# A change to a kernel

A Trainium2 kernel in Tile for eight cores. Each change is traced through the code before it is run; then its result is given, and at the end why.

## The inputs

From the reference program:

~~~python
kernel_name = 'mk_adj_ffn_d1_adj_r2_82391d'
~~~

The reference program's inputs, by name, type and shape, before any split over the cores:

~~~text
x: bfloat16 [3327, 256]
adj: bfloat16 [3327, 3327]
L0_gnn_weight: bfloat16 [256, 256]
L0_gnn_bias: bfloat16 [256]
L0_ffn_gate_w: bfloat16 [8, 256]
L0_ffn_w1: bfloat16 [8, 768, 256]
L0_ffn_w3: bfloat16 [8, 768, 256]
L0_ffn_w2: bfloat16 [8, 256, 768]
L0_ffn_sw1: bfloat16 [1536, 256]
L0_ffn_sw3: bfloat16 [1536, 256]
L0_ffn_sw2: bfloat16 [256, 1536]
~~~

## The kernel

This version passes the check below.

~~~python
import contextlib
from concourse import bass, mybir
from concourse.libnrt import PhysicalAddress, get_dma_mask_from_physical, physical_to_logical_core_id
BF = mybir.dt.bfloat16
F32 = mybir.dt.float32
ACT = mybir.ActivationFunctionType
OP = mybir.AluOpType
AX = mybir.AxisListType
ENG = mybir.EngineType
NODE = 128
N = 3327
D = 256
NT = 26
ROWS = 416
TP = 104
NJ = 4
HR = 208
E = 8
CAP = 128
EPS = 1e-5
def input_shard_spec():
    ex = (("core_a", "core_b", "hbm"), None, None)
    return {
        "L0_ffn_w1": ex,
        "L0_ffn_w3": ex,
        "L0_ffn_w2": ex,
        "L0_ffn_sw1": (("core_b", "hbm"), "core_a"),
        "L0_ffn_sw3": (("core_b", "hbm"), "core_a"),
        "L0_ffn_sw2": ("core_a", ("core_b", "hbm")),
    }
def kernel(tc, ins, outs):
    nc = tc.nc
    groups = [list(range(8))]
    x, adj, out = ins["x"], ins["adj"], outs[0]
    with contextlib.ExitStack() as st_, contextlib.ExitStack() as st_g, contextlib.ExitStack() as st_c:
        cst = st_.enter_context(tc.sbuf_pool(name="const", bufs=1))
        wp = st_.enter_context(tc.sbuf_pool(name="wts", bufs=1))
        wk = st_.enter_context(tc.sbuf_pool(name="work", bufs=1))
        pp = st_.enter_context(tc.psum_pool(name="ps", bufs=1))
        gk = st_g.enter_context(tc.sbuf_pool(name="gnn", bufs=1))
        st_.enter_context(tc.manual_schedule())
        def bank(shape, dt=F32, nm="ps"):
            return pp.tile(shape, dt, name=nm, tag="ps", bufs=6)
        def bank2(shape, dt=F32, nm="acc"):
            return pp.tile(shape, dt, name=nm, tag="acc", bufs=2)
        xt = gk.tile([128, NT, D], BF, name="xt")
        an = gk.tile([TP, NJ, N], BF, name="an")
        w1r = gk.tile([128, 6, D], BF, name="w1r")
        w3r = gk.tile([128, 6, D], BF, name="w3r")
        w2r = wk.tile([128, 2, 768], BF, name="w2r")
        s1r = gk.tile([128, 3, 128], BF, name="s1r")
        s3r = gk.tile([128, 3, 128], BF, name="s3r")
        s2r = gk.tile([128, 384], BF, name="s2r")
        xo = wk.tile([TP, NJ, D], BF, name="xo")
        gw = cst.tile([E, D], BF, name="gw")
        wg = cst.tile([128, 2, D], BF, name="wg")
        bg = cst.tile([TP, D], BF, name="bg")
        ln_chunks = [(g, min(g + 4, NT)) for g in range(0, NT, 4)]
        def load_x(eng, a, b):
            eng.dma_start(out=xt[:, a:b, :], in_=x[a * 128:b * 128, :].rearrange("(t p) d -> p t d", p=128))
        load_x(nc.scalar, 0, 4)
        load_x(nc.scalar, 4, 8)
        pid = nc.sync.partition_id()
        start = nc.s_assert_within(pid * ROWS - pid // 7, 0, N - ROWS, skip_runtime_bounds_check_because="the core index is in range(8)")
        arows = adj[bass.ds(start, ROWS), :].rearrange("(j p) k -> p j k", p=TP)
        def load_adj(h, a, b):
            nc.sync.dma_start(out=an[:, 2 * h:2 * h + 2, a:b], in_=arows[:, 2 * h:2 * h + 2, a:b])
        load_adj(0, 0, 1024)
        load_x(nc.sync, 8, 14)
        load_adj(0, 1024, 2048)
        load_x(nc.sync, 14, 20)
        load_adj(0, 2048, N)
        load_x(nc.sync, 20, 25)
        nc.sync.dma_start(out=s1r[:], in_=ins["L0_ffn_sw1"].rearrange("(p j) d -> p j d", j=3))
        nc.sync.dma_start(out=s3r[:], in_=ins["L0_ffn_sw3"].rearrange("(p j) d -> p j d", j=3))
        nc.sync.dma_start(out=s2r[:], in_=ins["L0_ffn_sw2"][:, :])
        load_adj(1, 0, 1664)
        load_adj(1, 1664, N)
        nc.sync.dma_start(out=xo[:], in_=x[bass.ds(start, ROWS), :].rearrange("(j p) d -> p j d", p=TP))
        nc.sync.dma_start(out=w1r[:], in_=ins["L0_ffn_w1"].rearrange("o (p j) d -> p (o j) d", j=6))
        nc.sync.dma_start(out=w3r[:], in_=ins["L0_ffn_w3"].rearrange("o (p j) d -> p (o j) d", j=6))
        nc.sync.dma_start(out=w2r[:], in_=ins["L0_ffn_w2"].rearrange("o (k p) h -> p (o k) h", p=128))
        ident = cst.tile([128, 128], BF, name="ident")
        nc.gpsimd.memset(ident[:], 1.0)
        nc.gpsimd.affine_select(out=ident[:], in_=ident[:], compare_op=OP.is_equal, fill=0.0, base=0, pattern=[[-1, 128]], channel_multiplier=1)
        nc.gpsimd.dma_start(out=xt[:127, 25, :], in_=x[25 * 128:N, :])
        nc.gpsimd.dma_start(out=wg[:], in_=ins["L0_gnn_weight"].rearrange("(k p) f -> p k f", p=128))
        nc.gpsimd.dma_start(out=bg[:], in_=ins["L0_gnn_bias"][:].unsqueeze(0).to_broadcast([TP, D]))
        nc.gpsimd.dma_start(out=gw[:], in_=ins["L0_ffn_gate_w"][:, :])
        warm = bank([128, 8, 128], BF, "warm")
        for i in range(44):
            nc.tensor.transpose(warm[:, i % 8, :], ident[:], ident[:])
        ones = cst.tile([TP, TP], BF, name="ones")
        nc.gpsimd.memset(ones[:], 1.0)
        tri = cst.tile([TP, TP], BF, name="tri")
        nc.gpsimd.affine_select(out=tri[:], in_=ones[:], compare_op=OP.is_gt, fill=0.0, base=0, pattern=[[1, TP]], channel_multiplier=-1)
        slotb = cst.tile([TP, CAP], BF, name="slotb")
        nc.gpsimd.iota(slotb[:], pattern=[[1, CAP]], base=1, channel_multiplier=0, allow_small_or_imprecise_dtypes=True)
        io8 = cst.tile([TP, E], F32, name="io8")
        nc.gpsimd.iota(io8[:], pattern=[[1, E]], base=0, channel_multiplier=0, allow_small_or_imprecise_dtypes=True)
        tkb = cst.tile([128, ROWS], BF, name="tkb")
        nc.gpsimd.iota(tkb[:], pattern=[[1, ROWS]], base=-2 * TP, channel_multiplier=0, allow_small_or_imprecise_dtypes=True)
        wr = wk.tile([TP, NJ, E, 2], BF, name="wr")
        nc.gpsimd.iota(wr[:, :, :, 1], pattern=[[TP, NJ], [0, E]], base=-2 * TP, channel_multiplier=1, allow_small_or_imprecise_dtypes=True)
        epsc = cst.tile([128, 1], F32, name="epsc")
        nc.vector.memset(epsc[:], EPS)
        mvx = wk.tile([128, NT, 2], F32, name="mvx")
        nc.vector.memset(mvx[:, 25, :], 1.0)
        swT = wp.tile([128, 9, 128], BF, name="swT")
        exT = wp.tile([128, 36, 128], BF, name="exT")
        shw = wp.tile([128, 8, 9, 128], BF, name="shw")
        exA = [wp.tile([128, 8, 12, 128], BF, name=f"exA{i}") for i in range(2)]
        exB = wp.tile([128, 8, 12, 128], BF, name="exB")
        cc = st_c.enter_context(tc.collective(replica_groups=groups, shared_outs=[shw[:], exA[0][:], exA[1][:], exB[:]], sems=4))
        def exchange(i, dst, src):
            inc = cc.remote_dma_broadcast_einops(
                dst.rearrange("p r b f -> p r (b f)"), src.rearrange("p b f -> p (b f)"),
                remote_sem=cc.sems[i], repeat="R p f -> S p R f")
            cc.wait_inc(cc.sems[i], inc, acquire=[dst[:]])
        stx = wk.tile([128, NT, 6], F32, name="stx")
        rsx = wk.tile([128, NT], F32, name="rsx")
        nbx = wk.tile([128, NT], F32, name="nbx")
        kp = [128] * 25 + [127]
        how = ["papp", "papp", "papp", "papp", "papp", "pavv", "va"]
        def ln_stats(t):
            nc.vector.bn_stats(stx[:kp[t], t, :], xt[:kp[t], t, :])
            if t:
                ln_aggr(t - 1)
        def ln_aggr(t):
            nc.vector.bn_aggr(mvx[:kp[t], t, :], stx[:kp[t], t, :])
        def ln_sqrt(c):
            a, b = ln_chunks[c]
            nc.scalar.activation(rsx[:, a:b], mvx[:, a:b, 1], ACT.Sqrt, bias=epsc[:])
        def ln_scale(c):
            a, b = ln_chunks[c]
            nc.vector.reciprocal(rsx[:, a:b], rsx[:, a:b])
            nc.vector.scalar_tensor_tensor(nbx[:, a:b], mvx[:, a:b, 0], -1.0, rsx[:, a:b], OP.mult, OP.mult)
        def ln_apply(c, which):
            a, b = ln_chunks[c]
            for t in range(a, b):
                w = how[c][t - a]
                if w not in which:
                    continue
                p = kp[t]
                v, r, n = xt[:p, t, :], rsx[:p, t:t + 1], nbx[:p, t:t + 1]
                if w == "p":
                    nc.gpsimd.tensor_scalar(v, v, r, n, OP.mult, OP.add)
                elif w == "a":
                    nc.scalar.activation(v, v, ACT.Identity, bias=n, scale=r)
                else:
                    nc.vector.tensor_scalar(v, v, r, n, OP.mult, OP.add)
        G = [list(range(g, min(g + 4, NT))) for g in range(0, NT, 4)]
        zp = [pp.tile([128, 2, HR], F32, name=f"z{h}", tag="acc", bufs=2) for h in range(2)]
        tps, aTs = {}, {}
        def four(tp, n=4):
            return tp.rearrange("p a b -> p (a b)")[:, :n * HR].rearrange("p (u i) -> p u i", u=n)
        def T(h, g):
            tps[h, g] = tv = four(bank([128, 8, 128], BF, "tp"))
            for u, t in enumerate(G[g]):
                for j in range(2):
                    nc.tensor.transpose(tv[:kp[t], u, j * TP:(j + 1) * TP], an[:, 2 * h + j, t * 128:t * 128 + kp[t]], ident[:TP, :TP])
        def V(h, g, cp=None):
            cp = cp or nc.scalar.copy
            tv = tps.pop((h, g))
            aTs[h, g] = aT = gk.tile([128, 4, HR], BF, name="aT", tag="aT", bufs=10)
            if G[g][-1] == 25:
                cp(aT[:, 0, :], tv[:, 0, :])
                cp(aT[:127, 1, :], tv[:127, 1, :])
            else:
                cp(aT[:], tv)
        def Z(h, g):
            aT = aTs.pop((h, g))
            for u, t in enumerate(G[g]):
                for k in range(2):
                    nc.tensor.matmul(zp[h][:, k, :], lhsT=xt[:kp[t], t, k * 128:(k + 1) * 128], rhs=aT[:kp[t], u, :], start=(t == 0 and k == 0), stop=(t == NT - 1), skip_group_check=True)
        def transposes(dst, srcs, cp, bank=bank):
            tp = bank([128, 8, 128], BF, "tp")
            for i, s in enumerate(srcs):
                nc.tensor.transpose(tp[:, i, :], s, ident[:])
            cp(dst, tp[:, :len(srcs), :])
        x1 = wk.tile([TP, NJ, D], F32, name="x1")
        x1n = wk.tile([TP, NJ, D], BF, name="x1n")
        xT = wk.tile([128, 2, ROWS], BF, name="xT")
        s2 = wk.tile([TP, NJ, 6], F32, name="s2")
        mv = wk.tile([TP, NJ, 2], F32, name="mv")
        rs = wk.tile([TP, NJ], F32, name="rs")
        lg = wk.tile([TP, NJ, E], F32, name="lg")
        zTs, gps = {}, {}
        def z_out(h):
            zTs[h] = zT = wk.tile([128, 2, HR], BF, name="zT", tag="zT", bufs=2)
            nc.vector.tensor_copy(zT[:], zp[h][:])
        def zw(h):
            zT = zTs[h]
            gps[h] = gp = bank([128, 2, D], F32, "gp")
            for u in range(2):
                for k in range(2):
                    nc.tensor.matmul(gp[:TP, u, :], lhsT=zT[:, k, u * TP:(u + 1) * TP], rhs=wg[:, k, :], start=(k == 0), stop=(k == 1))
        def x1_stats(h):
            js = (2 * h, 2 * h + 1)
            for j in js:
                nc.vector.tensor_tensor(x1[:, j, :], gps[h][:TP, j - 2 * h, :], x1[:, j, :], OP.add)
            for j in js:
                nc.vector.bn_stats(s2[:, j, :], x1[:, j, :])
            for j in js:
                nc.vector.bn_aggr(mv[:, j, :], s2[:, j, :])
        def x1_norm(h):
            js = slice(2 * h, 2 * h + 2)
            nc.scalar.activation(rs[:, js], mv[:, js, 1], ACT.Sqrt, bias=epsc[:TP, :])
            nc.vector.reciprocal(rs[:, js], rs[:, js])
            for j in (2 * h, 2 * h + 1):
                nc.vector.tensor_scalar(x1n[:, j, :], x1[:, j, :], mv[:, j, 0:1], rs[:, j:j + 1], OP.subtract, OP.mult)
        def x1_T(h):
            tv = four((bank2 if h else bank)([128, 8, 128], BF, "tp"), 2)
            for k in range(2):
                for j in range(2):
                    nc.tensor.transpose(tv[:, k, j * TP:(j + 1) * TP], x1n[:, 2 * h + j, k * 128:(k + 1) * 128], ident[:TP, :TP])
            nc.vector.tensor_copy(xT[:, :, h * HR:(h + 1) * HR], tv)
        def gate(h):
            lps = (bank2 if h else bank)([128, 512], F32, "lps")
            for j in (2 * h, 2 * h + 1):
                for k in range(2):
                    nc.tensor.matmul(lps[:TP, j * E:(j + 1) * E], lhsT=xT[:, k, j * TP:(j + 1) * TP], rhs=gT[:, k, :], start=(k == 0), stop=(k == 1))
            js = slice(2 * h, 2 * h + 2)
            nc.vector.tensor_copy(lg[:, js, :], lps[:TP, 2 * h * E:(2 * h + 2) * E].rearrange("p (j e) -> p j e", j=2))
        mx = wk.tile([TP, NJ, 8], F32, name="mx")
        ix = wk.tile([TP, NJ, 8], mybir.dt.uint32, name="ix")
        def top2(h):
            for j in (2 * h, 2 * h + 1):
                nc.vector.max(mx[:, j, :], lg[:, j, :])
                nc.vector.max_index(ix[:, j, :], mx[:, j, :], lg[:, j, :])
        src = [w[:, hh * 3 + c, k * 128:(k + 1) * 128] for hh in range(2) for w in (w1r, w3r) for c in range(3) for k in range(2)]
        src += [w2r[:, k, j::6] for j in range(6) for k in range(2)]
        def own_T(g, cp=None):
            transposes(exT[:, 8 * g:min(8 * g + 8, 36), :], src[8 * g:8 * g + 8], cp or nc.scalar.copy, bank2)
            if g == 1:
                exchange(1, exA[0], exT[:, 0:12, :])
            elif g == 2:
                exchange(2, exA[1], exT[:, 12:24, :])
            elif g == 4:
                exchange(3, exB, exT[:, 24:36, :])
        def stats(a, b):
            for t in range(a, b):
                ln_stats(t)
        vcp = nc.vector.tensor_copy
        stats(0, 7)
        ln_sqrt(0)
        ln_scale(0)
        T(0, 0); T(0, 1)
        V(0, 0)
        ln_apply(0, "pa")
        stats(7, 11)
        ln_sqrt(1)
        V(0, 1)
        Z(0, 0)
        ln_scale(1)
        ln_apply(1, "pa")
        T(0, 2); T(0, 3)
        V(0, 2)
        Z(0, 1)
        stats(11, 15)
        ln_sqrt(2)
        ln_scale(2)
        ln_apply(2, "pa")
        V(0, 3)
        T(0, 4); T(0, 5)
        Z(0, 2)
        stats(15, 19)
        ln_sqrt(3)
        V(0, 4)
        ln_scale(3)
        ln_apply(3, "pa")
        T(0, 6)
        Z(0, 3)
        stats(19, 23)
        ln_sqrt(4)
        V(0, 5)
        ln_scale(4)
        ln_apply(4, "pa")
        stats(23, 26)
        ln_aggr(25)
        ln_sqrt(5)
        ln_sqrt(6)
        V(0, 6)
        ln_scale(5)
        ln_scale(6)
        ln_apply(5, "pav")
        ln_apply(6, "av")
        for j in range(NJ):
            nc.gpsimd.tensor_tensor(x1[:, j, :], xo[:, j, :], bg[:], OP.add)
        stp = [s1r[:, j, :] for j in range(3)] + [s3r[:, j, :] for j in range(3)] + [s2r[:, j::3] for j in range(3)]
        transposes(swT[:, 0:8, :], stp[0:8], vcp)
        tp = bank([128, 8, 128], BF, "tp")
        nc.tensor.transpose(tp[:, 0, :], stp[8], ident[:])
        gT = cst.tile([128, 2, E], BF, name="gT")
        for k in range(2):
            nc.tensor.transpose(tp[:, 1 + k, :E], gw[:, k * 128:(k + 1) * 128], ident[:E, :E])
        vcp(swT[:, 8, :], tp[:, 0, :])
        vcp(gT[:], tp[:, 1:3, :E])
        exchange(0, shw, swT)
        T(1, 0)
        V(1, 0)
        Z(0, 4)
        T(1, 1)
        V(1, 1, vcp)
        Z(0, 5)
        T(1, 2)
        V(1, 2)
        Z(0, 6)
        z_out(0)
        Z(1, 0)
        zw(0)
        x1_stats(0)
        T(1, 3)
        V(1, 3)
        Z(1, 1)
        T(1, 4)
        x1_norm(0)
        V(1, 4)
        Z(1, 2)
        T(1, 5); T(1, 6)
        V(1, 5); V(1, 6)
        Z(1, 3)
        x1_T(0)
        own_T(0)
        Z(1, 4)
        Z(1, 5)
        gate(0)
        top2(0)
        Z(1, 6)
        z_out(1)
        own_T(1)
        zw(1)
        x1_stats(1)
        own_T(2)
        x1_norm(1)
        st_g.close()
        fk = st_.enter_context(tc.sbuf_pool(name="ffn", bufs=1, reuse_waits="tile"))
        gsh = fk.tile([128, 12, ROWS], BF, name="gsh")
        hps = {}
        def shared_h(h, m):
            hs = slice(h * HR, (h + 1) * HR)
            hp = [bank([128, 2, HR], F32, f"h{v}") for v in range(2)]
            for v in range(2):
                for u in range(2):
                    q, jj = divmod(m + u, 3)
                    for k in range(2):
                        nc.tensor.matmul(hp[v][:, u, :], lhsT=shw[:, k * 4 + q, v * 3 + jj, :], rhs=xT[:, k, hs], start=(k == 0), stop=(k == 1))
            hps[h, m] = hp
        def shared_g(h, m):
            hs = slice(h * HR, (h + 1) * HR)
            hp = hps.pop((h, m))
            sl = fk.tile([128, 2, HR], BF, name="sl", tag="sl", bufs=3)
            nc.scalar.activation(sl[:], hp[0][:], ACT.Silu)
            nc.vector.tensor_tensor(gsh[:, m:m + 2, hs], sl[:], hp[1][:], OP.mult)
        def shared_both(h, m):
            shared_h(h, m)
            shared_g(h, m)
        ixf = wk.tile([TP, NJ, 2], F32, name="ixf")
        bc = lambda ap: ap.to_broadcast([TP, NJ, E])
        iob = io8[:].unsqueeze(1).to_broadcast([TP, NJ, E])
        mk = wk.tile([TP, NJ, E], F32, name="mk")
        m2 = wk.tile([TP, NJ, E], F32, name="m2")
        mb = wk.tile([TP, NJ, E], BF, name="mb")
        dl = wk.tile([TP, NJ, E], F32, name="dl")
        th = wk.tile([TP, NJ, E], F32, name="th")
        den = wk.tile([TP, NJ, E], F32, name="den")
        ex = wk.tile([TP, NJ, E], F32, name="ex")
        sm = wk.tile([TP, NJ, 1], F32, name="sm")
        pos = wk.tile([TP, NJ, E], F32, name="pos")
        pm = fk.tile([TP, NJ, E, CAP], BF, name="pm")
        def masks():
            nc.vector.tensor_copy(ixf[:], ix[:, :, 0:2])
            nc.vector.tensor_tensor(mk[:], iob, bc(ixf[:, :, 0:1]), OP.is_equal)
            nc.vector.tensor_tensor(m2[:], iob, bc(ixf[:, :, 1:2]), OP.is_equal)
            nc.vector.tensor_tensor(mk[:], mk[:], m2[:], OP.add)
            nc.vector.tensor_copy(mb[:], mk[:])
        def tanhs():
            nc.vector.tensor_tensor(dl[:], lg[:], bc(mx[:, :, 0:1]), OP.subtract)
            nc.scalar.activation(th[:], dl[:], ACT.Tanh, scale=0.5)
        def prefix():
            qps = bank([128, 512], F32, "qps")
            for j in range(NJ):
                for i in range(j + 1):
                    nc.tensor.matmul(qps[:TP, j * E:(j + 1) * E], lhsT=(tri if i == j else ones)[:], rhs=mb[:, i, :], start=(i == 0), stop=(i == j))
            nc.vector.scalar_tensor_tensor(pos[:], qps[:TP, :NJ * E].rearrange("p (j e) -> p j e", j=NJ), 1.0, mk[:], OP.add, OP.mult)
        def onehots(eng, es):
            for e in es:
                for j in range(NJ):
                    eng.tensor_scalar(pm[:, j, e, :], slotb[:], pos[:, j, e:e + 1], None, OP.is_equal)
        def scores():
            nc.vector.tensor_scalar(den[:], th[:], -1.0, 1.0, OP.mult, OP.add)
            nc.vector.reciprocal(den[:], den[:])
            nc.vector.scalar_tensor_tensor(ex[:], th[:], 1.0, den[:], OP.add, OP.mult)
            nc.vector.tensor_reduce(sm[:], ex[:], AX.X, OP.add)
            nc.vector.reciprocal(sm[:], sm[:])
            nc.vector.tensor_tensor(ex[:], ex[:], mk[:], OP.mult)
            nc.vector.tensor_tensor(wr[:, :, :, 0], ex[:], bc(sm[:]), OP.mult)
        shared_h(0, 0)
        shared_h(0, 2)
        shared_h(0, 4)
        x1_T(1)
        shared_g(0, 0)
        shared_h(0, 6)
        gate(1)
        shared_g(0, 2)
        top2(1)
        shared_h(0, 8)
        shared_g(0, 4)
        masks()
        shared_h(0, 10)
        shared_g(0, 6)
        shared_h(1, 0)
        prefix()
        shared_g(0, 8)
        tanhs()
        onehots(nc.gpsimd, (5, 6, 7))
        shared_h(1, 2)
        onehots(nc.vector, (0,))
        shared_g(0, 10)
        own_T(3)
        own_T(4)
        st_c.close()
        scores()
        shared_h(1, 4)
        shared_g(1, 0)
        for i, m in enumerate((6, 8, 10)):
            onehots(nc.vector, (1 + i,))
            shared_h(1, m)
            shared_g(1, m - 4)
        shared_g(1, 8)
        onehots(nc.vector, (4,))
        shared_g(1, 10)
        acc = [pp.tile([128, 2, D], F32, name=f"acc{i}", tag="acc", bufs=2) for i in range(2)]
        def shared_out(j):
            for m in range(12):
                q, jj = divmod(m, 3)
                nc.tensor.matmul(acc[j // 2][:TP, j % 2, :], lhsT=gsh[:, m, j * TP:(j + 1) * TP], rhs=shw[:, q::4, 6 + jj, :], start=(m == 0 and j % 2 == 0), stop=False, skip_group_check=True)
        xg = fk.tile([128, 2, E * CAP], BF, name="xg")
        pmf = pm.rearrange("p j e s -> p j (e s)")
        def gather(half):
            for k in range(2):
                xp = bank([128, 512], F32, "xp")
                for j in range(NJ):
                    nc.tensor.matmul(xp[:], lhsT=x1n[:, j, k * 128:(k + 1) * 128], rhs=pmf[:, j, half * 512:(half + 1) * 512], start=(j == 0), stop=(j == NJ - 1))
                (nc.vector.tensor_copy if k else nc.scalar.copy)(xg[:, k, half * 512:(half + 1) * 512], xp[:])
        shared_out(0)
        shared_out(2)
        gather(0)
        gather(1)
        wps = bank([128, E, 2], F32, "wps")
        for e in range(E):
            for j in range(NJ):
                nc.tensor.matmul(wps[:, e, :], lhsT=pm[:, j, e, :], rhs=wr[:, j, e, :], start=(j == 0), stop=(j == NJ - 1))
        ws = wk.tile([128, E, 2], F32, name="ws")
        nc.vector.tensor_copy(ws[:], wps[:])
        pt = fk.tile([128, E, ROWS], BF, name="pt")
        for e in range(E):
            nc.vector.tensor_scalar(pt[:, e, :], tkb[:], ws[:, e, 1:2], ws[:, e, 0:1], OP.is_equal, OP.mult)
        ge = fk.tile([128, E, 6, CAP], BF, name="ge")
        def expert_h(e, hh):
            hp = [bank([128, 3, CAP], F32, f"h{v}") for v in range(2)]
            for v in range(2):
                for c in range(3):
                    for k in range(2):
                        nc.tensor.matmul(hp[v][:, c, :], lhsT=exA[hh][:, e, v * 6 + c * 2 + k, :], rhs=xg[:, k, e * CAP:(e + 1) * CAP], start=(k == 0), stop=(k == 1))
            sl = fk.tile([128, 3, CAP], BF, name="sle", tag="sle", bufs=3)
            nc.scalar.activation(sl[:], hp[0][:], ACT.Silu)
            nc.vector.tensor_tensor(ge[:, e, hh * 3:hh * 3 + 3, :], sl[:], hp[1][:], OP.mult)
        ye = fk.tile([128, E, D], BF, name="ye")
        def expert_y(e):
            yp = bank([128, 512], F32, "yp")
            for c in range(6):
                nc.tensor.matmul(yp[:, :D], lhsT=ge[:, e, c, :], rhs=exB[:, e, 2 * c:2 * c + 2, :], start=(c == 0), stop=(c == 5))
            (nc.vector.tensor_copy if e % 2 else nc.scalar.copy)(ye[:, e, :], yp[:, :D])
        for e in range(E):
            expert_h(e, 0)
        for e in range(E):
            expert_h(e, 1)
            if e >= 6:
                expert_y(e - 6)
        for e in range(2, E):
            expert_y(e)
        om = fk.tile([TP, NJ, D], BF, name="om")
        every = fk.tile([TP, NJ, 8, D], BF, name="every")
        order = (0, 2, 1, 3)
        for j in order:
            if j % 2:
                shared_out(j)
            for e in range(E):
                nc.tensor.matmul(acc[j // 2][:TP, j % 2, :], lhsT=pt[:, e, j * TP:(j + 1) * TP], rhs=ye[:, e, :], start=False, stop=(e == E - 1), skip_group_check=True)
            nc.vector.tensor_tensor(om[:, j, :], acc[j // 2][:TP, j % 2, :], x1[:, j, :], OP.add)
        phys = {physical_to_logical_core_id(p, 0): p for p in range(NODE)}
        ob = out[0:7 * ROWS, :].rearrange("(r j p) d -> j p r d", p=TP, j=NJ)
        with tc.collective(replica_groups=groups, shared_outs=[every[:]], sems=NJ) as cc:
            for arm in tc.SwitchCoreId([ENG.Pool, ENG.SP, ENG.Activation], n=NODE):
                rank = arm.logical % 8
                root = phys[arm.logical - rank]
                if rank:
                    to = PhysicalAddress.from_phys(root, node_id=0)
                    mask = get_dma_mask_from_physical(int(arm), root)
                    for i, j in enumerate(order):
                        cc.remote_dma(every[:, j, rank, :], om[:, j, :], remote_sem=cc.sems[i], pid=to.pnc, routing_id=to.rid, dma_engine_mask=mask)
                else:
                    cc.wait_entry_barrier(synchronizes=[every[:]])
                    inc = sum(get_dma_mask_from_physical(phys[arm.logical + r], root).bit_count() for r in range(1, 8))
                    for i, j in enumerate(order):
                        cc.wait_inc(cc.sems[i], inc, acquire=[every[:, j, 1:8, :]])
                        nc.scalar.dma_start(out=ob[j, :, 0, :], in_=om[:, j, :])
                        nc.sync.dma_start(out=ob[j, :, 1:7, :], in_=every[:, j, 1:7, :])
                        b = 7 * ROWS - 1 + j * TP
                        z = 1 if j == 0 else 0
                        nc.scalar.dma_start(out=out[b + z:b + TP, :], in_=every[z:TP, j, 7, :])
~~~

## The check

Each version is built for the chip and then run in the instruction-level simulator with its race detector on. The run must end, and the outputs must be finite and agree with the reference within bounds. A version can fail by a data race, a semaphore race, a deadlock, NaN or inf, wrong values, a read of memory that it has not written, or a refusal by the build. The simulator fills memory that was never written with NaN and refuses most reads of bytes that still belong to an earlier tile. Tile gives a tile its slot at its first write; tiles of one tag take their slots in the order in which the code first writes them, while other ready work may be reordered; a deadlock over slots is found when the kernel is built.

## Change 1, to the kernel above

~~~diff
--- before.py
+++ after.py
@@ -1,5 +1,5 @@
 import contextlib
-from concourse import bass, mybir
+from concourse import bass, dve_ops, mybir
 from concourse.libnrt import PhysicalAddress, get_dma_mask_from_physical, physical_to_logical_core_id
 BF = mybir.dt.bfloat16
 F32 = mybir.dt.float32
@@ -16,8 +16,10 @@
 NJ = 4
 HR = 208
 E = 8
-CAP = 128
 EPS = 1e-5
+NK = 7
+SLOTS = 2 * ROWS
+BIG = 3.3895313892515355e38
 def input_shard_spec():
     ex = (("core_a", "core_b", "hbm"), None, None)
     return {
@@ -32,7 +34,7 @@
     nc = tc.nc
     groups = [list(range(8))]
     x, adj, out = ins["x"], ins["adj"], outs[0]
-    with contextlib.ExitStack() as st_, contextlib.ExitStack() as st_g, contextlib.ExitStack() as st_c:
+    with contextlib.ExitStack() as st_, contextlib.ExitStack() as st_g, contextlib.ExitStack() as st_c, contextlib.ExitStack() as st_f:
         cst = st_.enter_context(tc.sbuf_pool(name="const", bufs=1))
         wp = st_.enter_context(tc.sbuf_pool(name="wts", bufs=1))
         wk = st_.enter_context(tc.sbuf_pool(name="work", bufs=1))
@@ -40,9 +42,7 @@
         gk = st_g.enter_context(tc.sbuf_pool(name="gnn", bufs=1))
         st_.enter_context(tc.manual_schedule())
         def bank(shape, dt=F32, nm="ps"):
-            return pp.tile(shape, dt, name=nm, tag="ps", bufs=6)
-        def bank2(shape, dt=F32, nm="acc"):
-            return pp.tile(shape, dt, name=nm, tag="acc", bufs=2)
+            return pp.tile(shape, dt, name=nm, tag="ps", bufs=8)
         xt = gk.tile([128, NT, D], BF, name="xt")
         an = gk.tile([TP, NJ, N], BF, name="an")
         w1r = gk.tile([128, 6, D], BF, name="w1r")
@@ -94,14 +94,18 @@
         nc.gpsimd.memset(ones[:], 1.0)
         tri = cst.tile([TP, TP], BF, name="tri")
         nc.gpsimd.affine_select(out=tri[:], in_=ones[:], compare_op=OP.is_gt, fill=0.0, base=0, pattern=[[1, TP]], channel_multiplier=-1)
-        slotb = cst.tile([TP, CAP], BF, name="slotb")
-        nc.gpsimd.iota(slotb[:], pattern=[[1, CAP]], base=1, channel_multiplier=0, allow_small_or_imprecise_dtypes=True)
+        io128 = cst.tile([TP, 128], BF, name="io128")
+        nc.gpsimd.iota(io128[:], pattern=[[1, 128]], base=0, channel_multiplier=0, allow_small_or_imprecise_dtypes=True)
+        io7 = cst.tile([TP, 2 * NJ, NK], F32, name="io7")
+        nc.gpsimd.iota(io7[:], pattern=[[0, 2 * NJ], [1, NK]], base=0, channel_multiplier=0, allow_small_or_imprecise_dtypes=True)
+        edge = cst.tile([TP, 2 * NJ, NK], F32, name="edge")
+        nc.gpsimd.iota(edge[:], pattern=[[0, 2 * NJ], [128, NK]], base=128, channel_multiplier=0, allow_small_or_imprecise_dtypes=True)
         io8 = cst.tile([TP, E], F32, name="io8")
         nc.gpsimd.iota(io8[:], pattern=[[1, E]], base=0, channel_multiplier=0, allow_small_or_imprecise_dtypes=True)
         tkb = cst.tile([128, ROWS], BF, name="tkb")
         nc.gpsimd.iota(tkb[:], pattern=[[1, ROWS]], base=-2 * TP, channel_multiplier=0, allow_small_or_imprecise_dtypes=True)
-        wr = wk.tile([TP, NJ, E, 2], BF, name="wr")
-        nc.gpsimd.iota(wr[:, :, :, 1], pattern=[[TP, NJ], [0, E]], base=-2 * TP, channel_multiplier=1, allow_small_or_imprecise_dtypes=True)
+        tokc = cst.tile([TP, 2, NJ], F32, name="tokc")
+        nc.gpsimd.iota(tokc[:], pattern=[[0, 2], [TP, NJ]], base=-2 * TP, channel_multiplier=1, allow_small_or_imprecise_dtypes=True)
         epsc = cst.tile([128, 1], F32, name="epsc")
         nc.vector.memset(epsc[:], EPS)
         mvx = wk.tile([128, NT, 2], F32, name="mvx")
@@ -150,7 +154,7 @@
                 else:
                     nc.vector.tensor_scalar(v, v, r, n, OP.mult, OP.add)
         G = [list(range(g, min(g + 4, NT))) for g in range(0, NT, 4)]
-        zp = [pp.tile([128, 2, HR], F32, name=f"z{h}", tag="acc", bufs=2) for h in range(2)]
+        zp = [bank([128, 2, HR], F32, f"z{h}") for h in range(2)]
         tps, aTs = {}, {}
         def four(tp, n=4):
             return tp.rearrange("p a b -> p (a b)")[:, :n * HR].rearrange("p (u i) -> p u i", u=n)
@@ -173,13 +177,14 @@
             for u, t in enumerate(G[g]):
                 for k in range(2):
                     nc.tensor.matmul(zp[h][:, k, :], lhsT=xt[:kp[t], t, k * 128:(k + 1) * 128], rhs=aT[:kp[t], u, :], start=(t == 0 and k == 0), stop=(t == NT - 1), skip_group_check=True)
-        def transposes(dst, srcs, cp, bank=bank):
+        def transposes(dst, srcs, cp):
             tp = bank([128, 8, 128], BF, "tp")
             for i, s in enumerate(srcs):
                 nc.tensor.transpose(tp[:, i, :], s, ident[:])
             cp(dst, tp[:, :len(srcs), :])
         x1 = wk.tile([TP, NJ, D], F32, name="x1")
-        x1n = wk.tile([TP, NJ, D], BF, name="x1n")
+        x1n = wk.tile([128, NJ, D], BF, name="x1n")
+        nc.gpsimd.memset(x1n[96:, :, :], 0.0)
         xT = wk.tile([128, 2, ROWS], BF, name="xT")
         s2 = wk.tile([TP, NJ, 6], F32, name="s2")
         mv = wk.tile([TP, NJ, 2], F32, name="mv")
@@ -208,15 +213,15 @@
             nc.scalar.activation(rs[:, js], mv[:, js, 1], ACT.Sqrt, bias=epsc[:TP, :])
             nc.vector.reciprocal(rs[:, js], rs[:, js])
             for j in (2 * h, 2 * h + 1):
-                nc.vector.tensor_scalar(x1n[:, j, :], x1[:, j, :], mv[:, j, 0:1], rs[:, j:j + 1], OP.subtract, OP.mult)
+                nc.vector.tensor_scalar(x1n[:TP, j, :], x1[:, j, :], mv[:, j, 0:1], rs[:, j:j + 1], OP.subtract, OP.mult)
         def x1_T(h):
-            tv = four((bank2 if h else bank)([128, 8, 128], BF, "tp"), 2)
+            tv = four(bank([128, 8, 128], BF, "tp"), 2)
             for k in range(2):
                 for j in range(2):
-                    nc.tensor.transpose(tv[:, k, j * TP:(j + 1) * TP], x1n[:, 2 * h + j, k * 128:(k + 1) * 128], ident[:TP, :TP])
+                    nc.tensor.transpose(tv[:, k, j * TP:(j + 1) * TP], x1n[:TP, 2 * h + j, k * 128:(k + 1) * 128], ident[:TP, :TP])
             nc.vector.tensor_copy(xT[:, :, h * HR:(h + 1) * HR], tv)
         def gate(h):
-            lps = (bank2 if h else bank)([128, 512], F32, "lps")
+            lps = bank([128, 512], F32, "lps")
             for j in (2 * h, 2 * h + 1):
                 for k in range(2):
                     nc.tensor.matmul(lps[:TP, j * E:(j + 1) * E], lhsT=xT[:, k, j * TP:(j + 1) * TP], rhs=gT[:, k, :], start=(k == 0), stop=(k == 1))
@@ -231,7 +236,7 @@
         src = [w[:, hh * 3 + c, k * 128:(k + 1) * 128] for hh in range(2) for w in (w1r, w3r) for c in range(3) for k in range(2)]
         src += [w2r[:, k, j::6] for j in range(6) for k in range(2)]
         def own_T(g, cp=None):
-            transposes(exT[:, 8 * g:min(8 * g + 8, 36), :], src[8 * g:8 * g + 8], cp or nc.scalar.copy, bank2)
+            transposes(exT[:, 8 * g:min(8 * g + 8, 36), :], src[8 * g:8 * g + 8], cp or nc.scalar.copy)
             if g == 1:
                 exchange(1, exA[0], exT[:, 0:12, :])
             elif g == 2:
@@ -317,18 +322,18 @@
         x1_norm(0)
         V(1, 4)
         Z(1, 2)
+        own_T(0)
         T(1, 5); T(1, 6)
         V(1, 5); V(1, 6)
         Z(1, 3)
         x1_T(0)
-        own_T(0)
         Z(1, 4)
         Z(1, 5)
+        own_T(1)
         gate(0)
         top2(0)
         Z(1, 6)
         z_out(1)
-        own_T(1)
         zw(1)
         x1_stats(1)
         own_T(2)
@@ -358,43 +363,122 @@
         ixf = wk.tile([TP, NJ, 2], F32, name="ixf")
         bc = lambda ap: ap.to_broadcast([TP, NJ, E])
         iob = io8[:].unsqueeze(1).to_broadcast([TP, NJ, E])
-        mk = wk.tile([TP, NJ, E], F32, name="mk")
+        m1 = wk.tile([TP, NJ, E], F32, name="m1")
+        c1 = wk.tile([TP, NJ, E], F32, name="c1")
+        s1 = wk.tile([TP, NJ, E], F32, name="s1")
+        s2_ = wk.tile([TP, NJ, E], F32, name="s2_")
+        sl2 = wk.tile([TP, 2, NJ], F32, name="sl2")
+        wc = wk.tile([TP, 2, NJ], F32, name="wc")
+        gek = wk.tile([TP, 2 * NJ, NK], F32, name="gek")
+        hi = wk.tile([TP, 2 * NJ], F32, name="hi")
+        lo = wk.tile([TP, 2 * NJ], F32, name="lo")
+        bt = wk.tile([TP, 2 * NJ, 2, NK], BF, name="bt")
+        tab = wk.tile([1, 2, E], mybir.dt.int32, name="tab")
+        ws = wk.tile([128, 2, NK], F32, name="ws")
         m2 = wk.tile([TP, NJ, E], F32, name="m2")
-        mb = wk.tile([TP, NJ, E], BF, name="mb")
+        mb = wk.tile([TP, NJ, 2, E], BF, name="mb")
+        c2 = wk.tile([TP, NJ, E], F32, name="c2")
         dl = wk.tile([TP, NJ, E], F32, name="dl")
         th = wk.tile([TP, NJ, E], F32, name="th")
         den = wk.tile([TP, NJ, E], F32, name="den")
         ex = wk.tile([TP, NJ, E], F32, name="ex")
         sm = wk.tile([TP, NJ, 1], F32, name="sm")
-        pos = wk.tile([TP, NJ, E], F32, name="pos")
-        pm = fk.tile([TP, NJ, E, CAP], BF, name="pm")
+        pos = wk.tile([128, NJ, E], F32, name="pos")
+        nc.gpsimd.memset(pos[96:, :, :], -1.0 - 2 * TP)
         def masks():
             nc.vector.tensor_copy(ixf[:], ix[:, :, 0:2])
-            nc.vector.tensor_tensor(mk[:], iob, bc(ixf[:, :, 0:1]), OP.is_equal)
+            nc.vector.tensor_tensor(m1[:], iob, bc(ixf[:, :, 0:1]), OP.is_equal)
             nc.vector.tensor_tensor(m2[:], iob, bc(ixf[:, :, 1:2]), OP.is_equal)
-            nc.vector.tensor_tensor(mk[:], mk[:], m2[:], OP.add)
-            nc.vector.tensor_copy(mb[:], mk[:])
+            nc.vector.tensor_tensor(mb[:, :, 0, :], m1[:], m2[:], OP.add)
+            nc.vector.tensor_tensor(c1[:], iob, bc(ixf[:, :, 0:1]), OP.is_gt)
+            nc.vector.tensor_tensor(c2[:], iob, bc(ixf[:, :, 1:2]), OP.is_gt)
+            nc.vector.tensor_tensor(mb[:, :, 1, :], c1[:], c2[:], OP.add)
+        def prefix():
+            qps = bank([128, 512], F32, "qps")
+            qr = qps[:TP, :NJ * E].rearrange("p (j e) -> p j e", j=NJ)
+            qs = qps[:TP, NJ * E:2 * NJ * E].rearrange("p (j e) -> p j e", j=NJ)
+            for j in range(NJ):
+                for i in range(j + 1):
+                    nc.tensor.matmul(qr[:, j, :], lhsT=(tri if i == j else ones)[:], rhs=mb[:, i, 0, :], start=(i == 0), stop=(i == j))
+            for j in range(NJ):
+                for i in range(j + 1):
+                    nc.tensor.matmul(qs[:, j, :], lhsT=(tri if i == j else ones)[:], rhs=mb[:, i, 0, :], start=(i == 0), stop=False)
+                for i in range(NJ):
+                    nc.tensor.matmul(qs[:, j, :], lhsT=ones[:], rhs=mb[:, i, 1, :], start=False, stop=(i == NJ - 1))
+            cps = qps[:1, 2 * NJ * E:2 * NJ * E + 2 * E]
+            for j in range(NJ):
+                nc.tensor.matmul(cps, lhsT=ones[:, 0:1], rhs=mb[:, j, :, :], start=(j == 0), stop=(j == NJ - 1))
+            nc.vector.tensor_scalar(tab[:, 0, :], cps[:, 0:E], 1.0, None, OP.max)
+            nc.vector.tensor_copy(tab[:, 1, :], cps[:, E:2 * E])
+            nc.vector.scalar_tensor_tensor(pos[:TP], qr, 1.0, mb[:, :, 0, :], OP.add, OP.mult)
+            nc.vector.tensor_scalar(pos[:TP], pos[:TP], -1.0 - 2 * TP, None, OP.add)
+            nc.vector.tensor_tensor(s1[:], m1[:], qs, OP.mult)
+            nc.vector.tensor_tensor(s2_[:], m2[:], qs, OP.mult)
+        def load_table():
+            skip = "counts of this core's tokens"
+            _, n = nc.values_load_multi_w_load_instructions(tab[:, 0, :], engines=[ENG.DVE, ENG.PE, ENG.Activation], min_val=1, max_val=ROWS, skip_runtime_bounds_check_because=skip)
+            _, st = nc.values_load_multi_w_load_instructions(tab[:, 1, :], engines=[ENG.DVE, ENG.Activation], min_val=0, max_val=SLOTS, skip_runtime_bounds_check_because=skip)
+            for eng in (nc.vector, nc.tensor, nc.scalar):
+                for e0 in (0, 4):
+                    eng.move_shape([eng.shape_register(e) for e in range(e0, e0 + 4)], [[(1, n[e])] for e in range(e0, e0 + 4)])
+            starts.extend(st)
+        starts = []
+        def dyn(eng, e, ap):
+            return ap.shape_from_register(eng.shape_register(e))
+        pms = {}
+        def onehots(eng, e):
+            pms[e] = pm = fk2.tile([128, NJ, ROWS], BF, name="pm", tag="pm", bufs=4)
+            cut = (lambda ap: ap) if eng is nc.gpsimd else (lambda ap: dyn(eng, e, ap))
+            for j in range(NJ):
+                eng.tensor_scalar(cut(pm[:, j, :]), cut(tkb[:]), pos[:, j, e:e + 1], None, OP.is_equal)
+        def gather(e):
+            pm = pms.pop(e)
+            for k in range(2):
+                xp = bank([128, 512], F32, "xp")
+                for j in range(NJ):
+                    nc.tensor.matmul(dyn(nc.tensor, e, xp[:, :ROWS]), lhsT=x1n[:, j, k * 128:(k + 1) * 128], rhs=dyn(nc.tensor, e, pm[:, j, :]), start=(j == 0), stop=(j == NJ - 1))
+                if k:
+                    nc.vector.tensor_copy(dyn(nc.vector, e, xg[:, k, e, :]), dyn(nc.vector, e, xp[:, :ROWS]))
+                else:
+                    nc.scalar.activation(dyn(nc.scalar, e, xg[:, k, e, :]), dyn(nc.scalar, e, xp[:, :ROWS]), ACT.Identity)
+        def slot_parts():
+            nc.vector.tensor_reduce(sl2[:, 0, :], s1[:], AX.X, OP.add)
+            nc.vector.tensor_reduce(sl2[:, 1, :], s2_[:], AX.X, OP.add)
+            sf = sl2.rearrange("p c j -> p (c j)")
+            nc.vector.tensor_tensor(gek[:], sf.unsqueeze(2).to_broadcast([TP, 2 * NJ, NK]), edge[:], OP.is_ge)
+            nc.vector.tensor_reduce(hi[:], gek[:], AX.X, OP.add)
+            nc.vector.scalar_tensor_tensor(lo[:], hi[:], -128.0, sf, OP.mult, OP.add)
+            nc.vector.tensor_tensor(gek[:], io7[:], hi[:].unsqueeze(2).to_broadcast([TP, 2 * NJ, NK]), OP.is_equal)
+            nc.vector.tensor_tensor(bt[:, :, 0, :], gek[:], tokc.rearrange("p c j -> p (c j)").unsqueeze(2).to_broadcast([TP, 2 * NJ, NK]), OP.mult)
+            for i in range(2 * NJ):
+                nc.gpsimd.tensor_scalar(ah[:, i, :], io128[:], lo[:, i:i + 1], None, OP.is_equal)
         def tanhs():
             nc.vector.tensor_tensor(dl[:], lg[:], bc(mx[:, :, 0:1]), OP.subtract)
             nc.scalar.activation(th[:], dl[:], ACT.Tanh, scale=0.5)
-        def prefix():
-            qps = bank([128, 512], F32, "qps")
-            for j in range(NJ):
-                for i in range(j + 1):
-                    nc.tensor.matmul(qps[:TP, j * E:(j + 1) * E], lhsT=(tri if i == j else ones)[:], rhs=mb[:, i, :], start=(i == 0), stop=(i == j))
-            nc.vector.scalar_tensor_tensor(pos[:], qps[:TP, :NJ * E].rearrange("p (j e) -> p j e", j=NJ), 1.0, mk[:], OP.add, OP.mult)
-        def onehots(eng, es):
-            for e in es:
-                for j in range(NJ):
-                    eng.tensor_scalar(pm[:, j, e, :], slotb[:], pos[:, j, e:e + 1], None, OP.is_equal)
         def scores():
             nc.vector.tensor_scalar(den[:], th[:], -1.0, 1.0, OP.mult, OP.add)
             nc.vector.reciprocal(den[:], den[:])
             nc.vector.scalar_tensor_tensor(ex[:], th[:], 1.0, den[:], OP.add, OP.mult)
             nc.vector.tensor_reduce(sm[:], ex[:], AX.X, OP.add)
             nc.vector.reciprocal(sm[:], sm[:])
-            nc.vector.tensor_tensor(ex[:], ex[:], mk[:], OP.mult)
-            nc.vector.tensor_tensor(wr[:, :, :, 0], ex[:], bc(sm[:]), OP.mult)
+            nc.vector.tensor_tensor(s1[:], ex[:], m1[:], OP.mult)
+            nc.vector.tensor_tensor(s2_[:], ex[:], m2[:], OP.mult)
+            nc.vector.tensor_reduce(wc[:, 0, :], s1[:], AX.X, OP.add)
+            nc.vector.tensor_reduce(wc[:, 1, :], s2_[:], AX.X, OP.add)
+            for c in range(2):
+                nc.vector.tensor_tensor(wc[:, c, :], wc[:, c, :], sm.rearrange("p j o -> p (j o)"), OP.mult)
+            nc.vector.tensor_tensor(bt[:, :, 1, :], gek[:], wc.rearrange("p c j -> p (c j)").unsqueeze(2).to_broadcast([TP, 2 * NJ, NK]), OP.mult)
+        def slot_table():
+            wps = bank([128, 2, NK], F32, "wps")
+            for i in range(2 * NJ):
+                nc.tensor.matmul(wps[:], lhsT=ah[:, i, :], rhs=bt[:, i, :, :], start=(i == 0), stop=(i == 2 * NJ - 1))
+            nc.vector.tensor_copy(ws[:], wps[:])
+        def scatter(eng, kt):
+            eng.tensor_scalar(pt[:, kt, :], tkb[:], ws[:, 0, kt:kt + 1], ws[:, 1, kt:kt + 1], OP.is_equal, OP.mult)
+        pt = fk.tile([128, NK, ROWS], BF, name="pt")
+        fk2 = st_f.enter_context(tc.sbuf_pool(name="route", bufs=1, reuse_waits="tile"))
+        xg = fk2.tile([128, 2, E, ROWS], BF, name="xg")
+        ah = fk2.tile([TP, 2 * NJ, 128], BF, name="ah")
         shared_h(0, 0)
         shared_h(0, 2)
         shared_h(0, 4)
@@ -412,82 +496,107 @@
         shared_h(1, 0)
         prefix()
         shared_g(0, 8)
-        tanhs()
-        onehots(nc.gpsimd, (5, 6, 7))
+        onehots(nc.gpsimd, 3)
+        load_table()
+        onehots(nc.vector, 0)
         shared_h(1, 2)
-        onehots(nc.vector, (0,))
         shared_g(0, 10)
         own_T(3)
+        shared_g(1, 0)
+        onehots(nc.vector, 1)
+        shared_h(1, 4)
         own_T(4)
         st_c.close()
+        gather(0)
+        shared_g(1, 2)
+        onehots(nc.vector, 2)
+        shared_h(1, 6)
+        gather(1)
+        onehots(nc.gpsimd, 7)
+        shared_g(1, 4)
+        onehots(nc.vector, 4)
+        gather(2)
+        shared_h(1, 8)
+        gather(3)
+        shared_g(1, 6)
+        onehots(nc.vector, 5)
+        gather(4)
+        shared_h(1, 10)
+        shared_g(1, 8)
+        onehots(nc.vector, 6)
+        gather(5)
+        shared_g(1, 10)
+        gather(6)
+        tanhs()
+        gather(7)
+        slot_parts()
         scores()
-        shared_h(1, 4)
-        shared_g(1, 0)
-        for i, m in enumerate((6, 8, 10)):
-            onehots(nc.vector, (1 + i,))
-            shared_h(1, m)
-            shared_g(1, m - 4)
-        shared_g(1, 8)
-        onehots(nc.vector, (4,))
-        shared_g(1, 10)
-        acc = [pp.tile([128, 2, D], F32, name=f"acc{i}", tag="acc", bufs=2) for i in range(2)]
+        acc = [bank([128, 2, D], F32, f"acc{i}") for i in range(2)]
         def shared_out(j):
             for m in range(12):
                 q, jj = divmod(m, 3)
                 nc.tensor.matmul(acc[j // 2][:TP, j % 2, :], lhsT=gsh[:, m, j * TP:(j + 1) * TP], rhs=shw[:, q::4, 6 + jj, :], start=(m == 0 and j % 2 == 0), stop=False, skip_group_check=True)
-        xg = fk.tile([128, 2, E * CAP], BF, name="xg")
-        pmf = pm.rearrange("p j e s -> p j (e s)")
-        def gather(half):
-            for k in range(2):
-                xp = bank([128, 512], F32, "xp")
-                for j in range(NJ):
-                    nc.tensor.matmul(xp[:], lhsT=x1n[:, j, k * 128:(k + 1) * 128], rhs=pmf[:, j, half * 512:(half + 1) * 512], start=(j == 0), stop=(j == NJ - 1))
-                (nc.vector.tensor_copy if k else nc.scalar.copy)(xg[:, k, half * 512:(half + 1) * 512], xp[:])
+        ges = {}
+        def expert_h(e):
+            ges[e] = ge = fk.tile([128, 6, ROWS], BF, name="ge", tag="ge", bufs=3)
+            for c in range(6):
+                hp = [bank([128, 512], F32, f"h{v}") for v in range(2)]
+                for v in range(2):
+                    for k in range(2):
+                        nc.tensor.matmul(dyn(nc.tensor, e, hp[v][:, :ROWS]), lhsT=exA[c // 3][:, e, v * 6 + (c % 3) * 2 + k, :], rhs=dyn(nc.tensor, e, xg[:, k, e, :]), start=(k == 0), stop=(k == 1))
+                sl = fk.tile([128, ROWS], BF, name="sle", tag="sle", bufs=3)
+                nc.scalar.activation(dyn(nc.scalar, e, sl[:]), dyn(nc.scalar, e, hp[0][:, :ROWS]), ACT.Silu)
+                nc.vector.custom_op(dve_ops.TENSOR_MUL_SAT, out=dyn(nc.vector, e, ge[:, c, :]), in0=dyn(nc.vector, e, sl[:]), in1=dyn(nc.vector, e, hp[1][:, :ROWS]), s0=BIG, s1=-BIG)
+        yt = [fk.tile([128, SLOTS + ROWS], BF, name=f"yt{i}") for i in range(2)]
+        ys = fk.tile([128, NK, D], BF, name="ys")
+        def expert_y(e):
+            ge = ges.pop(e)
+            for i in range(2):
+                yp = bank([128, 512], F32, "yp")
+                for c in range(6):
+                    nc.tensor.matmul(dyn(nc.tensor, e, yp[:, :ROWS]), lhsT=exB[:, e, 2 * c + i, :], rhs=dyn(nc.tensor, e, ge[:, c, :]), start=(c == 0), stop=(c == 5))
+                dst = yt[i][:, bass.ds(starts[e], ROWS)]
+                if i:
+                    nc.vector.tensor_copy(dst, yp[:, :ROWS])
+                else:
+                    nc.scalar.copy(dst, yp[:, :ROWS])
+        def slots_T(k0, k1, cp):
+            tp = bank([128, 4, D], BF, "tp")
+            for kt in range(k0, k1):
+                n = min(128, SLOTS - kt * 128)
+                for i in range(2):
+                    nc.tensor.transpose(tp[:n, kt - k0, i * 128:(i + 1) * 128], yt[i][:, kt * 128:kt * 128 + n], ident[:])
+            if k1 == NK:
+                cp(ys[:, k0:k1 - 1, :], tp[:, :k1 - 1 - k0, :])
+                cp(ys[:n, k1 - 1, :], tp[:n, k1 - 1 - k0, :])
+            else:
+                cp(ys[:, k0:k1, :], tp[:, :k1 - k0, :])
         shared_out(0)
+        slot_table()
         shared_out(2)
-        gather(0)
-        gather(1)
-        wps = bank([128, E, 2], F32, "wps")
+        for kt in (0, 1):
+            scatter(nc.vector, kt)
         for e in range(E):
-            for j in range(NJ):
-                nc.tensor.matmul(wps[:, e, :], lhsT=pm[:, j, e, :], rhs=wr[:, j, e, :], start=(j == 0), stop=(j == NJ - 1))
-        ws = wk.tile([128, E, 2], F32, name="ws")
-        nc.vector.tensor_copy(ws[:], wps[:])
-        pt = fk.tile([128, E, ROWS], BF, name="pt")
-        for e in range(E):
-            nc.vector.tensor_scalar(pt[:, e, :], tkb[:], ws[:, e, 1:2], ws[:, e, 0:1], OP.is_equal, OP.mult)
-        ge = fk.tile([128, E, 6, CAP], BF, name="ge")
-        def expert_h(e, hh):
-            hp = [bank([128, 3, CAP], F32, f"h{v}") for v in range(2)]
-            for v in range(2):
-                for c in range(3):
-                    for k in range(2):
-                        nc.tensor.matmul(hp[v][:, c, :], lhsT=exA[hh][:, e, v * 6 + c * 2 + k, :], rhs=xg[:, k, e * CAP:(e + 1) * CAP], start=(k == 0), stop=(k == 1))
-            sl = fk.tile([128, 3, CAP], BF, name="sle", tag="sle", bufs=3)
-            nc.scalar.activation(sl[:], hp[0][:], ACT.Silu)
-            nc.vector.tensor_tensor(ge[:, e, hh * 3:hh * 3 + 3, :], sl[:], hp[1][:], OP.mult)
-        ye = fk.tile([128, E, D], BF, name="ye")
-        def expert_y(e):
-            yp = bank([128, 512], F32, "yp")
-            for c in range(6):
-                nc.tensor.matmul(yp[:, :D], lhsT=ge[:, e, c, :], rhs=exB[:, e, 2 * c:2 * c + 2, :], start=(c == 0), stop=(c == 5))
-            (nc.vector.tensor_copy if e % 2 else nc.scalar.copy)(ye[:, e, :], yp[:, :D])
-        for e in range(E):
-            expert_h(e, 0)
-        for e in range(E):
-            expert_h(e, 1)
-            if e >= 6:
-                expert_y(e - 6)
-        for e in range(2, E):
-            expert_y(e)
+            expert_h(e)
+            if e >= 2:
+                expert_y(e - 2)
+        for kt in range(2, NK):
+            scatter(nc.gpsimd, kt)
+        expert_y(6)
+        expert_y(7)
+        st_f.close()
+        shared_out(1)
+        slots_T(0, 4, nc.vector.tensor_copy)
+        slots_T(4, 7, nc.scalar.copy)
+        shared_out(3)
+        fk3 = st_.enter_context(tc.sbuf_pool(name="outs", bufs=1, reuse_waits="tile"))
         om = fk.tile([TP, NJ, D], BF, name="om")
-        every = fk.tile([TP, NJ, 8, D], BF, name="every")
+        every = fk3.tile([TP, NJ, 8, D], BF, name="every")
         order = (0, 2, 1, 3)
         for j in order:
-            if j % 2:
-                shared_out(j)
-            for e in range(E):
-                nc.tensor.matmul(acc[j // 2][:TP, j % 2, :], lhsT=pt[:, e, j * TP:(j + 1) * TP], rhs=ye[:, e, :], start=False, stop=(e == E - 1), skip_group_check=True)
+            for kt in range(NK):
+                n = min(128, SLOTS - kt * 128)
+                nc.tensor.matmul(acc[j // 2][:TP, j % 2, :], lhsT=pt[:n, kt, j * TP:(j + 1) * TP], rhs=ys[:n, kt, :], start=False, stop=(kt == NK - 1), skip_group_check=True)
             nc.vector.tensor_tensor(om[:, j, :], acc[j // 2][:TP, j % 2, :], x1[:, j, :], OP.add)
         phys = {physical_to_logical_core_id(p, 0): p for p in range(NODE)}
         ob = out[0:7 * ROWS, :].rearrange("(r j p) d -> j p r d", p=TP, j=NJ)
~~~

### Trace

**1. Hunks in order.**
- Imports add `dve_ops`. `CAP` goes; `NK = 7`, `SLOTS = 832` and `BIG` come.
- `st_f` is added.
- Tag "acc" is removed: all PSUM tiles share tag "ps", `bufs=8`.
- New constants `io128`, `io7`, `edge`, `tokc`; `slotb` and `wr` go.
- `x1n` grows to 128 partitions, with a memset of `[96:]`.
- `own_T(0)` and `own_T(1)` move earlier.
- Routing is rewritten: `masks`, `prefix`, `load_table`, shape registers, `onehots`, `gather`, `slot_parts`, `scores`, `slot_table`, `scatter`.
- Pool `fk2` holds `pm`, `xg`, `ah`; pool `fk3` holds `every`.
- Experts run at the register width n[e], and `expert_y` writes `yt` at a register start. `slots_T` and the final matmuls use 7 slot tiles.

**2. Do eight PSUM slots suffice, with `zp` and `acc` in the same tag?** In the first phase zp[0] takes a slot at `Z(0,0)`, beside two or three `tp` tiles. Around the change of half, `zp[1]`, `gp`, `tp` and `lps` stay under eight. At `shared_h(0,0)`, `(0,2)`, `(0,4)` six banks are live and `x1_T(1)` is the seventh. Then `shared_g(0,0)` frees two before `shared_h(0,6)`. At `prefix()` the live ones are (0,8), (0,10), (1,0), which is six, plus `qps`. In the expert phase `acc` holds two, which leaves six for pairs of `hp` and one `yp` at a time. The consumers of each freed bank stand earlier in every queue, so no slot cycle appears.

**3. Do the four `pm` buffers lock?** First writes come in the order 3, 0, 1, 2, 7, 4, 5, 6. The fifth (7) needs one release, and `gather(0)` and `gather(1)` stand before it. When 4 is written, 3, 2 and 7 are live. `gather(2)` and `gather(3)` precede 5. For `ge` with three buffers, `expert_h(3)` follows `expert_y(0)`, whose `ges.pop(e)` is the last use of ge 0. Both rotations turn.

**4. Are the ranks and slots right?** `tri` is strict, so `qr` counts earlier tokens of that expert. `pos` becomes rank − 208 for a chosen token and −209 otherwise. `tkb` runs −208..207, so rank 0 hits column 0 and rank 415 column 415; bf16 holds these integers. Rows 104..127 of `pos` hold −209, from `memset(pos[96:], -1.0 - 2 * TP)`, and no `tkb` value matches it; `x1n` is zero there too. `qs` adds the selections whose expert index is below e, so slot = start + rank, and the counts sum to 832. In `slot_parts` a slot of 300 passes edges 128 and 256, so hi = 2 and lo = 44. Slots 832..895 receive token 0 with weight 0, and `n = min(128, SLOTS - kt * 128)` gives 64 at kt = 6. The arithmetic closes.

**5. Do the accumulation groups in `qps` hurt each other?** Each `qr`/`qs` group ends before the next group's `start=True`, and `cps` comes last. The Trainium skill says the first flag clears written bits over the bank and quadrants, not the data, so finished sums survive. In `acc`, j = 1 starts without the flag on columns whose bits j = 0 cleared, so they are overwritten first.

**6. Space.**
- `fk`: gsh 9984, sl 2496, pt 5824, ge 14976, sle 2496, yt 4992, ys 3584, om 2048, which is 46400 bytes.
- `fk2`: 13312 + 13312 + 2048 = 28672 bytes. `every` (16384) takes that place later.
- `wp`: 103680 bytes. `wk` is about 18.5 KB and `cst` about 4.5 KB.

The sum is near 202 KB of about 212,800 bytes, about 11 KB clear before padding.

**7. Operand legality.** `TENSOR_MUL_SAT` takes `sl` from SBUF and hp[1] from PSUM: one PSUM tensor, as VectorE requires. GpSimd's new operations (`pm`, `ah`, `pt`, memsets, iotas) touch SBUF only. `tp` as [128, 4, 256] bf16 is 2048 bytes, one bank. The definitions of `shape_register` and `dve_ops` are not printed.

**8. Does every consumer of a register-width write stay within that width?** `gather` writes `dyn(nc.tensor, e, xp[:, :ROWS])`, and both copies read it through `dyn`. `expert_h` reads `xg` through `dyn`, writes `hp` and `sl` through `dyn`, and reads them the same way. `ge` is read through `dyn` in `expert_y`. That chain is matched.

**9. And `yp`?** The write is `nc.tensor.matmul(dyn(nc.tensor, e, yp[:, :ROWS]), ...)`, which covers n[e] columns. The readers are `nc.vector.tensor_copy(dst, yp[:, :ROWS])` and `nc.scalar.copy(dst, yp[:, :ROWS])`, with `dst = yt[i][:, bass.ds(starts[e], ROWS)]`: 416 columns, with no `dyn`. The counts sum to 832 over eight experts, an average of 104. For a count such as 104, columns 104..415 of `yp` were never written by this tile. At most two experts can have n = 416, so at least six of the eight read past their own write.

**10. What lies in those columns?** The bank rotated through earlier `hp`, `xp` or shared `h` tiles, for instance `[128, 2, HR]`, which filled 416 fp32 columns. The bytes therefore belong to an earlier tile. The matmul's `start=True` clears bits, not data, and writes only the named columns. No memset of `yp` is printed.

**11. Would the values matter?** Expert e writes yt columns start..start+415, and expert e+1 starts at start + count and overwrites the excess. For the last expert the excess lies at 832 and beyond, up to 1247, inside `SLOTS + ROWS`. `slots_T` reads only 0..831. A count of 0 forced to 1 is overwritten likewise. The result is unaffected, so wrong values do not follow. The copy still reads the foreign bytes, and the check refuses most reads of bytes that still belong to an earlier tile, whatever becomes of the result. Harmless later use does not close this.

**12. Remaining places.** `own_T(2)`, the last reader of `w1r`/`w3r`, precedes `st_g.close()`; `own_T(3)` and `own_T(4)` read `w2r`, which is in `wk`. `every` reuses `fk2` bytes last read by `expert_h(7)`, and the root has `cc.wait_entry_barrier(synchronizes=[every[:]])`. The overlapping `yt` writes for one i stay on one engine, and Tile makes each wait for the one before. `s1` is overwritten in `scores` only after `slot_parts` has read it.

**13. Weighing.** Slots, arithmetic, space and accumulation groups hold. The one open fault is the full-width read of `yp` after a register-width write, met at `expert_y(0)` unless that expert has all 416 tokens, and independent of the schedule. The residual doubt is whether the simulator marks bytes by the executed width or by the static pattern of 416. The forecast is a refused read of another tile's bytes.

Verdict before the run: it reads memory that it has not written, or goes out of bounds (chance of passing: 27 in 100).

### Result

The version read memory that it had not written, or went out of bounds.

~~~text
concourse.bass_interp.WorkerFailure: Worker process crashed during simulation: 1 (exit code 1)
Worker 1 raised RuntimeError: Attempt to read data for psum tensor yp_1400 (id: 111) accessed memory that's potentially conflicting with
- h0_792 (line 45, id: 37)
- tp_991 (line 45, id: 49)
- xp_1141 (line 45, 
~~~

## Trying a fix

Steps 9 to 11 found this. On worker 1, `yp_1400` is the bank read over 416 columns after an n[e]-column write; `h0_792`, `tp_991` and `xp_1141` are its earlier users. The message is cut there. A repair must make `yp` own all 416 columns; a `memset` leaves `dst` untouched.

~~~diff
--- before.py
+++ after.py
@@ -554,4 +554,5 @@
             for i in range(2):
                 yp = bank([128, 512], F32, "yp")
+                nc.vector.memset(yp[:, :ROWS], 0.0)
                 for c in range(6):
                     nc.tensor.matmul(dyn(nc.tensor, e, yp[:, :ROWS]), lhsT=exB[:, e, 2 * c + i, :], rhs=dyn(nc.tensor, e, ge[:, c, :]), start=(c == 0), stop=(c == 5))
~~~

Each `yp` is written over 416 columns before its matmuls, whose first flag overwrites the n[e] used ones, so both copies read only bytes of `yp`. The memset waits only for users of its bank that stand earlier in the code, so no slot cycle comes, and no space is added. Overlapping `yt` excess is still overwritten in order. Left are faults hidden behind this one: register starts, `slots_T`, and `every` over the bytes of `fk2`. Chance of passing: 66 in 100.

The patched version passed the check.

The run confirms that bytes of an earlier tile were the fault; nothing was run on a chip. The patch cures it: both copies read only bytes written for `yp`. Each matmul group now waits for a VectorE memset, 16 in all. "A repair must make `yp` own all 416 columns" is too strong: reading only n[e] columns would also avoid foreign bytes (untried). "Overlapping `yt` excess is still overwritten" fails past column 831, which `slots_T` never reads.

## Why change 1 failed

The deciding rule is the checker's, confirmed by the message: most reads of bytes of an earlier tile are refused, these copies' among them, even where the result ignores them. By the code a chip would not be harmed (not run), since the leftovers are overwritten or never read; there the added memsets would change no result, and they only give the extra columns a written value. In the kernel before the change, `yp[:, :D]` was both written and read at one fixed width.

The trace in hindsight. Steps 9 and 10 decided it, by setting the register-width write against the 416-column read; step 11 rightly refused to close on the harmless later use. Step 4 is false in "Slots 832..895 receive token 0 with weight 0": `tokc` and `tkb` start at −208, so the value 0 means token 208; the weight is 0, so nothing changes. Step 13's doubt, whether the checker marks the executed width or the static 416, is settled for the executed width. Step 7 left `shape_register` and `dve_ops` open; the patched version, which keeps them and passes, shows that they build.

To carry over. When a change gives a matmul a register-held width, check that no reader of that PSUM tile takes more columns than that width, or that the further columns it takes were written for this tile before; harmless leftovers downstream do not satisfy this checker.
